# Transformer block: causal attention and code-quantized gated MLP, with layer norms

A Trainium2 kernel in Tile, and a series of changes to it. Each change is traced through the code, then its result is given.

The kernel normalizes 2048 rows of `x`, forms rotary Q and K and plain V for 16 heads in DRAM tiles, and runs causal attention on numbered steps that call `load_block`, `maxima`, `probabilities`, `weighted` and `total`. From step 0 on, matmuls of the generator `rest()` (the remaining Q, K and V work, then the first four output-projection row tiles) are mixed in, and `chain` fixes the order of all TensorE matmuls of this phase. Operands are split into a high and a low part whose products are summed in PSUM; the vector, scalar and GpSimd engines do the splits, exponentials and sums, and `load` issues every DMA from the sync queue. Tiles of one tag share the slots in `SLOTS` or the banks in `BANKS`, and a slot passes on when every access to its tile is done. The last part looks up gate, up and down weights from codes, multiplies, normalizes and adds the residual.

## The inputs

The reference program's inputs, by name, type and shape:

~~~text
L0_attn_hidden_states: float32 [1, 2048, 1024]
L0_attn_Wq: float32 [1024, 1024]
L0_attn_Wk: float32 [1024, 1024]
L0_attn_Wv: float32 [1024, 1024]
L0_attn_Wo: float32 [1024, 1024]
L0_ffn_gate_codes: int32 [2752, 1024]
L0_ffn_gate_scales: float32 [2752, 16]
L0_ffn_up_codes: int32 [2752, 1024]
L0_ffn_up_scales: float32 [2752, 16]
L0_ffn_down_codes: int32 [1024, 2752]
L0_ffn_down_scales: float32 [1024, 43]
~~~

## The kernel

This version passes the check below.

~~~python
from functools import partial
import numpy as np
import concourse.bass as bass
import concourse.tile as tile
from concourse import mybir
from concourse._compat import with_exitstack
from concourse.masks import make_identity
F32 = mybir.dt.float32
FR = mybir.dt.float32r
BF = mybir.dt.bfloat16
I32 = mybir.dt.int32
AF = mybir.ActivationFunctionType
ALU = mybir.AluOpType
AX = mybir.AxisListType
PSUM = bass.MemoryType.PSUM
DRAM = bass.MemoryType.DRAM
S = 2048
E = 1024
D = 64
I = 2752
P = 128
KE = E // P
NT = S // P
NC = S // 512
NIT = 22
EPS = 1e-5
BESIDE = 4
NEWX = 7
EARLY = 1000
STEP = 4
PACE = 3.35
MOST = 6
LAG = 2
AHEAD = 18
LOADS = 4
MASK = -1.0e9
L0 = (0.30380719900131226, -1.0)
L2 = (0.1301555633544922, 0.2558603286743164)
L4 = (0.09966795146465302, 0.11423042416572571)
L6 = (0.09105003625154495, 0.09105003625154495)
L8 = (0.08134990185499191, 0.07958029955625534)
L10 = (0.0918029397726059, 0.06250642240047455)
L12 = (0.12190717458724976, -0.046918854117393494)
L14 = (0.2770431637763977, -0.9393021464347839)
def it_cols(it):
    return 256 if it < NIT - 1 else 128
@with_exitstack
def block_kernel(ctx, tc, x, wq, wk, wv, wo, gu_codes, gu_scales, d_codes, d_scales, cos_sin, out):
    nc = tc.nc
    V, A, G, T = nc.vector, nc.scalar, nc.gpsimd, nc.tensor
    load = nc.sync.dma_start
    const = ctx.enter_context(tc.tile_pool(name="const", bufs=1))
    small = ctx.enter_context(tc.tile_pool(name="small", bufs=4))
    dram = ctx.enter_context(tc.tile_pool(name="dram", bufs=1, space=DRAM))
    sb = ctx.enter_context(tc.tile_pool(name="sb", bufs=1))
    ps = ctx.enter_context(tc.tile_pool(name="ps", bufs=1, space=PSUM))
    SLOTS = {"hd": (7, 8), "w": (3, 8), "xc": (4, 8), "pa": (6, 8), "pb": (2, 4), "f4": (4, 4), "pw": (3, 4), "t2": (3, 2), "ol": (1, 2)}
    BANKS = {"F": 1, "S": 3, "T": 1, "O": 1, "L": 2}
    BANK_ORDER = ("F", "S", "S", "S", "T", "O", "L", "L")
    def f32(ap):
        return ap.bitcast(F32)
    def slot(tag, shape, dtype, name):
        assert int(np.prod(shape[1:])) * 4 <= SLOTS[tag][1] * 1024, (tag, shape)
        return sb.tile(shape, dtype, tag=tag, name=name, bufs=SLOTS[tag][0])
    def bank(tag, name="bk"):
        return ps.tile([P, 512], F32, tag=tag, name=name, bufs=BANKS[tag])
    turn = [0, 0]
    def any_bank():
        turn[0] += 1
        return bank(BANK_ORDER[turn[0] % 8])
    def aside_bank():
        turn[1] += 1
        return bank("TLOL"[turn[1] % 4], "pt")
    made = slot("t2", [P, P], F32, "made")
    make_identity(nc, made)
    ident_r = const.tile([P, P], FR, name="ident_r")
    V.tensor_copy(ident_r, made)
    ident = f32(ident_r)
    masks = []
    for name, pattern, mult in (("mask_q", -1, 1), ("mask_k", 1, -1)):
        mf = slot("t2", [P, P], F32, "mask_f")
        G.memset(mf, 0.0)
        G.affine_select(out=mf, in_=mf, compare_op=ALU.is_ge, fill=MASK, base=0, pattern=[[pattern, P]], channel_multiplier=mult)
        masks.append(const.tile([P, P], FR, name=name))
        V.tensor_copy(masks[-1], mf)
    mask_q, mask_k = masks
    ones_l = const.tile([P, P], FR, name="ones_l")
    G.memset(f32(ones_l[:, :D]), 0.0)
    G.memset(f32(ones_l[:, D:]), 1.0)
    nhalf = const.tile([P, 1], F32, name="nhalf")
    G.memset(nhalf, -0.5)
    bias_of = {}
    for ab in (L2, L4, L6, L8, L10, L12, L14):
        bias_of[ab] = const.tile([P, 1], F32, tag=f"b{len(bias_of)}", name="bias")
        G.memset(bias_of[ab], ab[1])
    def after(ins, other):
        dep = mybir.DependencyInfo(mybir.DependencyClass.NoSync, mybir.DependencyReason.DATA)
        tc.add_manual_dep(ins.ins, other.ins.name, dep, reason="pace")
    def mm3(o, w, xx, first, last):
        r = T.matmul(o, lhsT=w[:, 0], rhs=xx[:, 0], start=first, stop=False)
        T.matmul(o, lhsT=w[:, 0], rhs=xx[:, 1], start=False, stop=False)
        T.matmul(o, lhsT=w[:, 1], rhs=xx[:, 0], start=False, stop=last)
        return r
    def split(hi, lo, src):
        A.copy(hi, src)
        V.tensor_tensor(lo, src, f32(hi), ALU.subtract)
    def ln_stats(row):
        st = small.tile([P, 2, 6], F32, tag="st", name="st")
        for i in range(2):
            V.bn_stats(st[:, i, :], row[i])
        mv = small.tile([P, 2], F32, tag="mv", name="mv")
        V.bn_aggr(mv, st.rearrange("p a b -> p (a b)"))
        ve = small.tile([P, 1], F32, tag="ve", name="ve")
        V.tensor_scalar(ve, mv[:, 1:2], EPS, None, ALU.add)
        rs = small.tile([P, 1], F32, tag="rs", name="rs")
        G.tensor_tensor(rs, ve, nhalf, ALU.pow)
        nb = small.tile([P, 1], F32, tag="nb", name="nb")
        V.tensor_scalar(nb, mv[:, 0:1], rs, -1.0, ALU.mult, ALU.mult)
        return mv[:, 0:1], rs, nb
    def halves(row):
        return row[:, :512], row[:, 512:]
    def normalize(dst, src, stats):
        A.activation(dst, src, AF.Identity, bias=stats[2], scale=stats[1])
    def transposed(row, tiles, cs):
        for g in range(0, KE, 4):
            pt = aside_bank().rearrange("p (k n) -> p k n", k=4)
            for k in range(4):
                T.transpose(pt[:, k], row[:, (g + k) * P : (g + k + 1) * P], ident)
            for k in range(0, 4, 2):
                d = tiles[(g + k) // 2]
                split(d[:, 0, :, cs], d[:, 1, :, cs], pt[:, k : k + 2])
    xd = [dram.tile([P, 4, 2, 2, 512], F32, tag=f"xd{c}", name=f"xd{c}") for c in range(NC)]
    yd = [dram.tile([P, E], F32, tag=f"yd{t}", name=f"yd{t}") for t in range(NT)]
    qs = [dram.tile([P, 2, S], F32, tag=f"qs{m}", name=f"qs{m}") for m in range(KE)]
    ks = [dram.tile([P, 2, S], F32, tag=f"ks{m}", name=f"ks{m}") for m in range(KE)]
    vs = [dram.tile([S, 2, P], F32, tag=f"vs{m}", name=f"vs{m}") for m in range(KE)]
    at = [dram.tile([E, 512], F32, tag=f"at{c}", name=f"at{c}") for c in range(NC)]
    x1d = dram.tile([S, E], F32, tag="x1d", name="x1d")
    ind = [[dram.tile([P, 2, 2, 512], F32, tag=f"ind{g}_{k}", name=f"ind{g}_{k}") for k in range(NIT)] for g in range(2)]
    def prep_w(w, m, scale, tag="w"):
        wf = slot("f4", [P, KE, P], F32, "wf")
        load(wf, w[:, m * P : (m + 1) * P].rearrange("(k p) n -> p k n", p=P))
        n = KE // 2 if tag == "pb" else KE
        parts = []
        for k0 in range(0, KE, n):
            t = slot(tag, [P, 2, n, P], FR, "w")
            for k in range(0, n, STEP):
                src, hi, lo = wf[:, k0 + k : k0 + k + STEP], t[:, 0, k : k + STEP], t[:, 1, k : k + STEP]
                A.activation(hi, src, AF.Copy, scale=scale)
                if m > 1:
                    V.scalar_tensor_tensor(lo, src, scale, f32(hi), ALU.mult, ALU.subtract)
                else:
                    if scale != 1.0:
                        G.tensor_scalar(src, src, scale, 0.0, ALU.mult, ALU.add)
                    G.tensor_tensor(lo, src, f32(hi), ALU.subtract)
            parts += [t[:, :, k, :] for k in range(n)]
        return parts
    def make_x(c):
        tiles = [slot(("pa", "xc", "hd", "xc")[c], [P, 2, 2, 512], FR, "xr") for _ in range(4)]
        for t in range(4):
            r = (4 * c + t) * P
            xt = slot("hd" if c == 0 or t == 3 else "pw", [P, E], F32, "xt")
            load(xt, x[r : r + P, :])
            mean, rs, _ = ln_stats(halves(xt))
            V.tensor_scalar(xt, xt, mean, rs, ALU.subtract, ALU.mult)
            transposed(xt, tiles, slice(t * P, (t + 1) * P))
        for kp in range(4):
            load(xd[c][:, kp], f32(tiles[kp]))
        return tiles
    def load_x(c):
        tiles = []
        for kp in range(4):
            tiles.append(slot("xc", [P, 2, 2, 512], FR, "xc"))
            load(f32(tiles[kp]), xd[c][:, kp])
        return tiles
    def prep_qkv(m, tags=("w", "w", "w")):
        return [prep_w(w, m, sc, tag) for w, sc, tag in zip((wq, wk, wv), (0.125, 1.0, 1.0), tags)]
    GAP = object()
    def qkv(m, c, ws, xs, ramp=False):
        cs = slice(c * 512, (c + 1) * 512)
        tab = slot("f4", [P, 2, 512], F32, "tab")
        load(tab, cos_sin[:, :, cs])
        for n in range(3):
            w = ws[n]
            o = bank("S" if ramp and n != 1 else "F", "qkv")
            for k in range(KE):
                xx = xs[k // 2][:, :, k % 2, :]
                yield T.matmul(o, lhsT=w[k][:, 0], rhs=xx[:, 0], start=k == 0, stop=False)
                yield T.matmul(o, lhsT=w[k][:, 0], rhs=xx[:, 1], start=False, stop=False)
                yield T.matmul(o, lhsT=w[k][:, 1], rhs=xx[:, 0], start=False, stop=k == KE - 1)
            t1 = slot("t2", [P, 512], F32, "t1")
            A.copy(t1, o)
            if n == 2:
                yield GAP
                pv = bank("F", "pv").rearrange("p (t n) -> p t n", t=4)
                for t in range(4):
                    yield T.transpose(pv[:, t, :], t1[:, t * P : (t + 1) * P], ident)
                vo = slot("f4", [P, 4, 2, 2, D], FR, "vo")
                src = pv.rearrange("p t (a d) -> p t a d", a=2)
                for a in range(2):
                    split(vo[:, :, a, 0, :], vo[:, :, a, 1, :], src[:, :, a, :])
                load(vs[m][cs].rearrange("(t p) a n -> p t (a n)", p=P), f32(vo.rearrange("p t a l d -> p t (a l d)")))
            else:
                sh = slot("t2", [P, 512], F32, "sh")
                V.stream_shuffle(sh, t1, [i ^ 1 for i in range(32)])
                V.tensor_tensor(t1, o, tab[:, 0, :], ALU.mult)
                G.tensor_tensor(sh, sh, tab[:, 1, :], ALU.mult)
                G.tensor_tensor(t1, t1, sh, ALU.add)
                hl = slot("f4", [P, 2, 512], FR, "hl")
                split(hl[:, 0, :], hl[:, 1, :], t1)
                load((qs, ks)[n][m][:, :, cs], f32(hl))
            yield GAP
    def early(f, *args):
        tc.trace_state.cur_priority -= EARLY
        r = f(*args)
        tc.trace_state.cur_priority += EARLY
        return r
    xs = [early(make_x, 0)]
    first = [early(prep_qkv, 0), prep_qkv(1, ("pa", "pa", "pb"))]
    def new_x(c):
        xs.append(early(make_x, c))
    def both(*steps):
        for m, c in steps:
            for _ in qkv(m, c, first[m], xs[c], ramp=True):
                pass
    new_x(1)
    both((0, 0), (1, 0))
    new_x(2)
    both((0, 1), (1, 1))
    new_x(3)
    both((0, 2), (0, 3), (1, 2), (1, 3))
    last = KE - 1
    order = [(h, J) for h in range(2 * last) for J in range(NC)]
    order += [(h, J) for J in range(NC) for h in (2 * last, 2 * last + 1)]
    units, chunks, begin = [], [], {}
    for h, J in order:
        begin[h, J] = len(units)
        units += [(h, J, kb) for kb in range(4 * J + 4)]
        chunks += [(h, J, j, i) for j in range(4) for i in range(J + 1)]
    kv_of, q_of, q_free, pw_of, of, done = {}, {}, [], [], {}, set()
    def head_room():
        ka, kb = slot("hd", [P, S], FR, "ka"), slot("hd", [P, S], FR, "kb")
        va, vb = slot("hd", [P, NT, P], FR, "va"), slot("pa", [P, NT, P], FR, "vb")
        G.memset(f32(kb[:D]), 0.0)
        G.memset(f32(kb[:1]), 1.0)
        G.memset(f32(vb[:, :, D:]), 1.0)
        return ka, kb, va, vb
    def load_block(h, J):
        m, r, cs = h // 2, h % 2 * D, slice(J * 512, J * 512 + 512)
        assert (m, J) in done, (h, J, step, spent)
        if h < 2 and J == 0:
            kv_of[h] = head_room()
        ka, kb, va, vb = kv_of[h % 2]
        for a in range(2):
            load(f32(ka[a * D : (a + 1) * D, cs]), ks[m][r : r + D, a, cs])
        load(f32(kb[D:, cs]), ks[m][r : r + D, 0, cs])
        if len(q_free) < 4 and not any(free for _, free in q_free):
            two = slot("pa", [P, 2, 2, 512], FR, "q")
            G.memset(f32(two[:D, :, 1]), 0.0)
            for i in range(2):
                q_free.append([two[:, i], True])
        entry = next(e for e in q_free if e[1])
        entry[1] = False
        q_of[h, J] = entry
        q = entry[0]
        for a in range(2):
            load(f32(q[a * D : (a + 1) * D, 0]), qs[m][r : r + D, 0, cs])
        load(f32(q[D:, 1]), qs[m][r : r + D, 1, cs])
        ts = slice(4 * J, 4 * J + 4)
        load(f32(va[:, ts]), vs[m][cs, h % 2, :].rearrange("(t p) n -> p t n", p=P))
        load(f32(vb[:, ts, :D]), vs[m][cs, h % 2, :D].rearrange("(t p) n -> p t n", p=P))
    tail = []
    def chain(mm):
        if tail:
            after(mm, tail[-1])
        tail[:] = [mm]
        return mm
    mx_of, later = {}, []
    def maxima(h, J, j, i):
        q, ka = q_of[h, J][0], kv_of[h % 2][0]
        b, e = i * 512, min(i * 512 + 512, (4 * J + j + 1) * P)
        diag = i == J
        s = bank("T", "mx")[:, : e - b]
        chain(T.matmul(s, lhsT=q[:, 0, j * P : (j + 1) * P], rhs=ka[:, b:e], start=True, stop=not diag))
        if diag:
            chain(T.matmul(s[:, e - b - P :], lhsT=ident_r, rhs=mask_q, start=False, stop=True))
        if (j, i) == (0, 0):
            mx_of[h, J] = small.tile([P, 4, 4], F32, tag="mxs", name="mxs")[:, :, : J + 1]
        mx = mx_of[h, J]
        V.tensor_reduce(mx[:, j, i : i + 1], s, AX.X, ALU.max, negate=True)
        if (j, i) == (3, J):
            nm = small.tile([P, 4], FR, tag="nm", name="nm")
            if J:
                V.tensor_reduce(nm, mx, AX.X, ALU.min)
            else:
                V.tensor_copy(nm, mx.rearrange("p a b -> p (a b)"))
            def row():
                r = bank("T", "row")
                for jj in range(4):
                    chain(T.matmul(r[:1, jj * P : (jj + 1) * P], lhsT=nm[:, jj : jj + 1], rhs=ident_r, start=jj == 0, stop=jj == 3))
                A.copy(q[:1, 1], r[:1])
            later.append((1, row))
    def columns_of(J, kb):
        j0 = max(0, kb - 4 * J)
        return slice(j0 * P, 512), slice(j0 * P, j0 * P + P) if kb >= 4 * J else None
    def probabilities(u, h, J, kb):
        q, (ka, kb_, _, _) = q_of[h, J][0], kv_of[h % 2]
        cs, diag = columns_of(J, kb)
        ks_ = slice(kb * P, kb * P + P)
        s = bank("S", "s")
        chain(T.matmul(s[:, cs], lhsT=ka[:, ks_], rhs=q[:, 0, cs], start=True, stop=False))
        chain(T.matmul(s[:, cs], lhsT=kb_[:, ks_], rhs=q[:, 1, cs], start=False, stop=diag is None))
        if diag:
            chain(T.matmul(s[:, diag], lhsT=ident_r, rhs=mask_k, start=False, stop=True))
        if kb == 4 * J + 3:
            q_of[h, J][1] = True
        A.activation(s[:, cs], s[:, cs], AF.Exp)
        if len(pw_of) < 4:
            if len(pw_of) % 2 == 0:
                two = slot(("hd", "pa")[len(pw_of) // 2], [P, 2, 2, 512], FR, "pw")
                room = [two[:, 0], two[:, 1]]
            pw_of.extend(room)
        pw = pw_of[u % 4]
        split(pw[:, 0, cs], pw[:, 1, cs], s[:, cs])
        if kb == 0:
            of[h, J] = bank("O", "o"), bank("L", "l"), slot("pw", [P, 2, 512], F32, "acc")
        acc = of[h, J][2][:, 0]
        if kb == 0:
            G.tensor_copy(acc, f32(pw[:, 0]))
        else:
            G.tensor_tensor(acc[:, cs], acc[:, cs], f32(pw[:, 0, cs]), ALU.add)
    def weighted(u, h, J, kb):
        o, ls, acc = of[h, J]
        _, _, va, vb = kv_of[h % 2]
        cs, _ = columns_of(J, kb)
        pw = pw_of[u % 4]
        end = kb == 4 * J + 3
        chain(T.matmul(o[:, cs], lhsT=va[:, kb], rhs=pw[:, 0, cs], start=kb == 0, stop=end))
        chain(T.matmul(ls[:, cs], lhsT=vb[:, kb], rhs=pw[:, 1, cs], start=kb == 0, stop=False))
        if not end:
            return
        y = acc[:D, 1]
        A.copy(y, o[D:, :])
        V.tensor_tensor(y, o[:D, :], y, ALU.add)
        a2 = slot("pb", [P, 2, 512], FR, "a2")
        split(a2[:, 0], a2[:, 1], acc[:, 0])
        def total():
            chain(T.matmul(ls, lhsT=ones_l, rhs=a2[:, 0], start=False, stop=False))
            chain(T.matmul(ls, lhsT=ones_l, rhs=a2[:, 1], start=False, stop=True))
            V.tensor_tensor(y, ls[:D, :], y, ALU.add)
            r = acc[:D, 0]
            V.reciprocal(r, ls[D:, :])
            G.tensor_tensor(y, y, r, ALU.mult)
            load(at[J][h * D : (h + 1) * D, :], y)
            done.add(("at", h, J))
        later.append((4, total))
    def prep_wo(k, tag):
        wf = slot("f4", [P, E], F32, "wof")
        load(wf, wo[k * P : (k + 1) * P, :])
        t = slot(tag, [P, 2, E], FR, "wo")
        A.copy(t[:, 0], wf)
        G.tensor_tensor(t[:, 1], wf, f32(t[:, 0]), ALU.subtract)
        return t[:, :, :512], t[:, :, 512:]
    wot = {}
    def project(t, y, beside):
        af = slot("f4", [P, KE, P], F32, "af")
        load(af, at[t // 4][:, t % 4 * P : (t % 4 + 1) * P].rearrange("(k p) n -> p k n", p=P))
        if beside:
            a2 = [slot("f4", [P, KE, P], FR, "a2") for _ in range(2)]
        else:
            a2 = slot("pa" if t % 2 else "hd", [P, 2, KE, P], FR, "a2")
            a2 = [a2[:, 0], a2[:, 1]]
        split(*a2, af)
        yield GAP
        for n in range(2):
            o = bank("F" if beside else "FSS"[(2 * t + n) % 3], "pj")
            for k in range(KE):
                yield T.matmul(o, lhsT=a2[0][:, k], rhs=wot[k][n][:, 0], start=k == 0, stop=False)
                yield T.matmul(o, lhsT=a2[0][:, k], rhs=wot[k][n][:, 1], start=False, stop=False)
                yield T.matmul(o, lhsT=a2[1][:, k], rhs=wot[k][n][:, 0], start=False, stop=k == KE - 1)
            A.copy(y[:, n * 512 : (n + 1) * 512], o)
            yield GAP
    def residual(t, y, xt):
        rows = slice(t * P, (t + 1) * P)
        load(xt, x[rows, :])
        normalize(y, y, ln_stats(halves(y)))
        G.tensor_tensor(xt, xt, y, ALU.add)
        load(x1d[rows, :], xt)
        normalize(y, xt, ln_stats(halves(xt)))
    def project_out(t, beside):
        y = slot("pb" if beside else "pw", [P, E], F32, "y")
        yield from project(t, y, beside)
        residual(t, y, slot("f4" if beside else "pb", [P, E], F32, "x1"))
        load(yd[t], y)
    def rest():
        for m in range(2, KE):
            ws = prep_qkv(m)
            for c in range(NC):
                yield from qkv(m, c, ws, load_x(c))
                done.add((m, c))
        for k in range(KE):
            wot[k] = prep_wo(k, "w" if k < 3 else "xc" if k < KE - 1 else "pa")
        for t in range(BESIDE):
            while not all(("at", h, t // 4) in done for h in range(2 * KE)):
                yield GAP
            yield from project_out(t, True)
    def chunk_place(n):
        h, J, j, i = chunks[n]
        if h == 0:
            return begin[0, J] - 4 - (4 * J + 4) + j * (J + 1) + i
        return n - (4 * J + 6 if h // 2 == last else AHEAD)
    step = spent = 0
    done |= {(m, c) for m in range(2) for c in range(NC)}
    work = {}
    def put(at_step, rank, f, *args):
        work.setdefault(at_step, []).append((rank, len(work), f, args))
    for n, c in enumerate(chunks):
        put(chunk_place(n), 2, maxima, *c)
    for h, J in order:
        put(min(chunk_place(n) for n in range(begin[h, J], begin[h, J] + 4 * J + 4)) - LOADS, 0, load_block, h, J)
    for u, (h, J, kb) in enumerate(units):
        put(u, 1, probabilities, u, h, J, kb)
        put(u + LAG + (kb == 0), 4, weighted, u, h, J, kb)
    fill = rest()
    for step in range(min(work), max(work) + 8):
        for n, f in [e for e in later if e[0] <= 1]:
            f()
        later[:] = [(n - 1, f) for n, f in later if n > 1]
        for rank in range(5):
            if rank == 3 and step >= 0:
                for _ in range(MOST):
                    if spent >= PACE * (step + 1):
                        break
                    mm = next(fill, GAP)
                    if mm is GAP:
                        break
                    chain(mm)
                    spent += 1
            for e in work.get(step, ()):
                if e[0] == rank:
                    e[2](*e[3])
    for _ in fill:
        pass
    x2, x2t = {}, {}
    def new_x2(c, tags):
        x2t[c], x2[c] = [], []
        for tag in tags:
            t = slot(tag, [P, 2, 2, 512], FR, "x2")
            x2t[c].append(t)
            x2[c] += [t[:, :, k] for k in range(2)]
    def columns(t):
        return slice(t % 4 * P, (t % 4 + 1) * P)
    def fill_x2(t):
        y = slot("pw", [P, E], F32, "y")
        load(y, yd[t])
        transposed(y, x2t[t // 4], columns(t))
    def project_now(t):
        for _ in project_out(t, False):
            pass
    def looked_up(codes, s0, s1, rows, tags=None):
        if tags:
            c8, sc = (slot(tag, [P, 512], F32, "cs") for tag in tags)
        else:
            cs = slot("pw", [P, 2, 512], F32, "cs")
            c8, sc = cs[:, 0], cs[:, 1]
        for r in range(0, P, rows):
            load(c8[r : r + rows].bitcast(I32), codes)
        load(sc[:D], s0.partition_broadcast(D))
        load(sc[D:], s1.partition_broadcast(D))
        l0 = slot("ol" if not tags else "t2", [P, 512], F32, "l0")
        V.tensor_scalar(l0, c8.bitcast(I32), L0[0], L0[1], ALU.mult, ALU.add)
        V.tensor_scalar(c8, c8.bitcast(I32), 1.0, -8.0, ALU.mult, ALU.add)
        def line(ab):
            ln = slot("t2", [P, 512], F32, "ln")
            A.activation(ln, c8, AF.Identity, bias=bias_of[ab], scale=ab[0])
            return ln
        mp = slot("f4", [P, 2, 512], F32, "mp")
        m, p = mp[:, 0], mp[:, 1]
        V.tensor_tensor(m, l0, line(L2), ALU.min)
        V.tensor_tensor(m, m, line(L4), ALU.min)
        V.scalar_tensor_tensor(m, line(L6), 0.0, m, ALU.min, ALU.min)
        l8 = line(L8)
        V.tensor_tensor(p, l8, line(L10), ALU.max)
        V.tensor_tensor(p, p, line(L12), ALU.max)
        V.tensor_tensor(p, p, line(L14), ALU.max)
        V.scalar_tensor_tensor(m, p, 0.0, m, ALU.max, ALU.add)
        V.tensor_tensor(m, m, sc, ALU.mult)
        return m
    def gate_up_weights(it, tags=None):
        w = it_cols(it)
        wt = [slot(tag, [P, 2, 4, w], FR, "wt") for tag in ("hd", "pa" if it % 2 else "hd")]
        kk = 512 // w
        def columns_of(k0):
            n = kk * w
            off = it * KE * 256 + k0 * w
            t = wt[k0 // 4][:, :, k0 % 4 : k0 % 4 + kk, :]
            m = looked_up(
                gu_codes[:, off : off + n], gu_scales[0:1, off : off + n], gu_scales[1:2, off : off + n], P, tags
            )
            split(t[:, 0].rearrange("p k n -> p (k n)"), t[:, 1].rearrange("p k n -> p (k n)"), m)
        return (it, wt, w), [partial(columns_of, k0) for k0 in range(0, KE, kk)]
    for t in range(BESIDE, NEWX):
        project_now(t)
    new_x2(0, ["hd"] * 4)
    new_x2(1, ["pa"] * 4)
    fills = list(range(8))
    now, steps = gate_up_weights(0, ("ol", "t2"))
    todo = [now]
    for t in range(NEWX, NT):
        project_now(t)
        if fills:
            fill_x2(fills.pop(0))
        if t >= 10 and steps:
            steps.pop(0)()
    new_x2(2, ["w"] * 3 + ["pa"])
    new_x2(3, ["xc"] * 4)
    for t in fills + list(range(8, NT)):
        fill_x2(t)
    def gate_up(it, wt, w, c):
        g = any_bank()
        hl = slot("pb", [P, 2, 512], FR, "hl")
        def product(o, a):
            for k in range(KE):
                mm3(o, wt[k // 4][:, :, k % 4, a : a + P], x2[c][k], k == 0, k == KE - 1)
        product(g, 0)
        rows = P if w == 256 else D
        inter, hi = f32(hl[:rows, 1, :]), hl[:rows, 0, :]
        if w == 256:
            u = any_bank()
            product(u, P)
        else:
            u = f32(hi)
            A.copy(u, g[D:P, :])
        A.activation(inter, g[:rows], AF.Silu)
        V.tensor_tensor(inter, u, inter, ALU.mult)
        split(hi, hl[:rows, 1, :], inter)
        load(ind[c // 2][it][:rows, c % 2], f32(hl[:rows]))
    for it in range(NIT):
        if it < NIT - 2:
            for c in range(NC):
                gate_up(*todo[it], c)
        if it + 1 < NIT:
            now, steps = gate_up_weights(it + 1)
            todo.append(now)
            for step in steps:
                step()
    for c in (1, 0, 2, 3):
        for it in todo[NIT - 2 :]:
            gate_up(*it, c)
    WD_TAGS = (
        ["pa"] * 4 + ["w"] * 3 + ["pa"] + ["xc"] * 3,
        ["pa", "xc"] + ["pa"] * 4 + ["w"] * 3 + ["pa", "xc"],
    )
    LAST = 4
    SECOND = 16
    XT_TAGS = ["f4"] * 4 + ["pb"] * 2 + ["pw"] * 2
    wd = {}
    def down_weights(n, kt):
        ns = slice(n * 512, (n + 1) * 512)
        if kt % 2 == 0:
            t = slot(WD_TAGS[n][kt // 2], [P, 2, 2, 512], FR, "wd")
            wd[n, kt], wd[n, kt + 1] = t[:, :, 0], t[:, :, 1]
        t = wd[n, kt]
        rows = P if kt < NIT - 1 else D
        b1 = min(2 * kt + 1, 42)
        m = looked_up(
            d_codes[kt * P : kt * P + rows, ns], d_scales[2 * kt : 2 * kt + 1, ns], d_scales[b1 : b1 + 1, ns], rows
        )
        if rows == P:
            split(t[:, 0], t[:, 1], m)
        else:
            A.copy(t[:, 0], m)
            V.tensor_tensor(t[D:, 0], m[D:], f32(t[D:, 0]), ALU.subtract)
    def load_inter(g, kt):
        t = slot("hd", [P, 2, 2, 512], FR, "it")
        if kt < NIT - 1:
            load(f32(t), ind[g][kt])
        else:
            for a in range(2):
                load(f32(t[a * D : (a + 1) * D]), ind[g][kt][:D])
        return t
    def down(o, it_, w, tt, first, last):
        i = it_[:, tt // 4, :, tt % 4 * P : (tt % 4 + 1) * P]
        if not last:
            mm3(o, i, w, first, False)
        else:
            T.matmul(o, lhsT=i[:, 0], rhs=w[:, 0], start=False, stop=False)
            T.matmul(o, lhsT=i[:, 1], rhs=w[:, 0], start=False, stop=True)
    def keep(t, o, n):
        if t % 4 == 0:
            kept.setdefault(n, []).append(slot(("hd", "xc")[n], [P, 4, 512], F32, "kept"))
        return A.copy(kept[n][t // 4][:, t % 4], o)
    def finish(t, left, right):
        xt = slot(XT_TAGS[t % 8], [P, E], F32, "xt")
        load(xt, x1d[t * P : (t + 1) * P, :])
        _, rs, nb = ln_stats((left, right))
        for src, h in ((right, slice(512, E)), (left, slice(0, 512))):
            A.activation(xt[:, h], xt[:, h], AF.Identity, bias=nb)
            V.scalar_tensor_tensor(xt[:, h], src, rs, xt[:, h], ALU.mult, ALU.add)
            load(out[t * P : (t + 1) * P, h], xt[:, h])
    kept = {}
    last = None
    left = [(n, kt) for n in range(2) for kt in range(NIT)]
    def make(upto):
        while left and 2 * NIT - len(left) < upto:
            down_weights(*left.pop(0))
    for n in range(2):
        for g in range(2):
            os = [any_bank() for _ in range(8)]
            final = n == 1 and g == 1
            its = []
            for kt in range(NIT):
                if (n, g) == (0, 0):
                    make(kt + 1)
                elif (n, g) == (0, 1):
                    with tc.issue_after(last.ins):
                        make(NIT + min(4 + kt, SECOND))
                it_ = load_inter(g, kt)
                if final and kt >= NIT - LAST:
                    its.append(it_)
                    continue
                for tt in range(8):
                    down(os[tt], it_, wd[n, kt], tt, kt == 0, kt == NIT - 1)
            for tt in range(8):
                t = 8 * g + tt
                for i, it_ in enumerate(its):
                    kt = NIT - LAST + i
                    down(os[tt], it_, wd[n, kt], tt, False, kt == NIT - 1)
                if final:
                    finish(t, kept[0][t // 4][:, t % 4], os[tt])
                else:
                    last = keep(t, os[tt], n)
            if (n, g) == (0, 1):
                with tc.issue_after(last.ins):
                    make(2 * NIT)
            if (n, g) == (1, 0):
                for t in range(8):
                    finish(t, *(kept[i][t // 4][:, t % 4] for i in range(2)))
def _tables():
    a = (np.arange(0, D, 2, dtype=np.float32) / np.float32(D)).astype(np.float64)
    inv = np.float32(1.0) / (10000.0**a).astype(np.float32)
    ang = (np.arange(S, dtype=np.float32)[:, None] * inv[None, :]).astype(np.float64)
    rep = lambda f: np.ascontiguousarray(np.tile(np.repeat(f(ang).astype(np.float32), 2, axis=1).T, (2, 1)))
    return rep(np.cos), rep(np.sin)
def _gate_up(gate, up):
    parts = []
    for it in range(NIT):
        s = slice(it * P, min((it + 1) * P, I))
        parts.append(np.concatenate([gate[s], up[s]], axis=0))
    return parts
def kernel(**inputs):
    import concourse.bacc as bacc
    from concourse.bass_utils import run_bass_kernel_spmd
    g = {k[3:]: np.asarray(v) for k, v in inputs.items()}
    codes = _gate_up(g["ffn_gate_codes"], g["ffn_up_codes"])
    scales = _gate_up(g["ffn_gate_scales"], g["ffn_up_scales"])
    gu_codes = np.concatenate([c.T.reshape(KE, P, -1).transpose(1, 0, 2).reshape(P, -1) for c in codes], axis=1)
    gu_scales = np.concatenate([s.T.reshape(KE, 2, -1).transpose(1, 0, 2).reshape(2, -1) for s in scales], axis=1)
    arrays = {
        "x": g["attn_hidden_states"].reshape(S, E),
        "wq": g["attn_Wq"],
        "wk": g["attn_Wk"],
        "wv": g["attn_Wv"],
        "wo": g["attn_Wo"],
        "gu_codes": gu_codes,
        "gu_scales": gu_scales,
        "d_codes": g["ffn_down_codes"].T,
        "d_scales": g["ffn_down_scales"].T,
        "cos_sin": np.stack(_tables(), axis=1),
    }
    arrays = {k: np.ascontiguousarray(v) for k, v in arrays.items()}
    nc = bacc.Bacc("TRN2", target_bir_lowering=False, num_devices=1)
    args = [nc.dram_tensor(f"in_{k}", v.shape, mybir.dt.from_np(v.dtype), kind="ExternalInput").ap() for k, v in arrays.items()]
    out = nc.dram_tensor("out_0", (S, E), F32, kind="ExternalOutput").ap()
    with tile.TileContext(nc, schedule_with_timeline_sim=True) as tc:
        block_kernel(tc, *args, out)
    r = run_bass_kernel_spmd(nc, [{f"in_{k}": v for k, v in arrays.items()}], core_ids=[0])
    return r.results[0]["out_0"].reshape(1, S, E)
~~~

## The check

Each version is built for the chip and then run in the instruction-level simulator with its race detector on. The run must end, and the outputs must be finite and agree with the reference within bounds. A version can fail by a data race (a PSUM bank conflict among them), a semaphore race, a deadlock, NaN or inf, wrong values, a read of memory that it has not written, or a refusal by the build. The simulator fills memory that was never written with NaN and refuses most reads of bytes that still belong to an earlier tile. Tile gives a tile its slot at its first write; tiles of one tag take their slots in the order in which the code first writes them, while other ready work may be reordered; a deadlock over slots is found when the kernel is built.

## Change 1, to the kernel above

~~~diff
--- before.py
+++ after.py
@@ -31,8 +31,8 @@
 PACE = 3.35
 MOST = 6
 LAG = 2
-AHEAD = 18
-LOADS = 4
+AHEAD = 20
+LOADS = 8
 MASK = -1.0e9
 L0 = (0.30380719900131226, -1.0)
 L2 = (0.1301555633544922, 0.2558603286743164)
@@ -135,6 +135,8 @@
     ks = [dram.tile([P, 2, S], F32, tag=f"ks{m}", name=f"ks{m}") for m in range(KE)]
     vs = [dram.tile([S, 2, P], F32, tag=f"vs{m}", name=f"vs{m}") for m in range(KE)]
     at = [dram.tile([E, 512], F32, tag=f"at{c}", name=f"at{c}") for c in range(NC)]
+    sums = [[dram.tile([2 * KE, 512], F32, tag=f"sm{a}{c}", name=f"sm{a}{c}") for c in range(NC)] for a in range(2)]
+    rcp = [dram.tile([2 * KE, 512], F32, tag=f"rc{c}", name=f"rc{c}") for c in range(NC)]
     x1d = dram.tile([S, E], F32, tag="x1d", name="x1d")
     ind = [[dram.tile([P, 2, 2, 512], F32, tag=f"ind{g}_{k}", name=f"ind{g}_{k}") for k in range(NIT)] for g in range(2)]
     def prep_w(w, m, scale, tag="w"):
@@ -176,7 +178,7 @@
     def prep_qkv(m, tags=("w", "w", "w")):
         return [prep_w(w, m, sc, tag) for w, sc, tag in zip((wq, wk, wv), (0.125, 1.0, 1.0), tags)]
     GAP = object()
-    def qkv(m, c, ws, xs, ramp=False):
+    def qkv(m, c, ws, xs, ramp=False, following=None):
         cs = slice(c * 512, (c + 1) * 512)
         tab = slot("f4", [P, 2, 512], F32, "tab")
         load(tab, cos_sin[:, :, cs])
@@ -190,6 +192,8 @@
                 yield T.matmul(o, lhsT=w[k][:, 1], rhs=xx[:, 0], start=False, stop=k == KE - 1)
             t1 = slot("t2", [P, 512], F32, "t1")
             A.copy(t1, o)
+            if following:
+                following[n] = prep_w((wq, wk, wv)[n], m + 1, (0.125, 1.0, 1.0)[n])
             if n == 2:
                 yield GAP
                 pv = bank("F", "pv").rearrange("p (t n) -> p t n", t=4)
@@ -203,7 +207,7 @@
             else:
                 sh = slot("t2", [P, 512], F32, "sh")
                 V.stream_shuffle(sh, t1, [i ^ 1 for i in range(32)])
-                V.tensor_tensor(t1, o, tab[:, 0, :], ALU.mult)
+                V.tensor_tensor(t1, t1, tab[:, 0, :], ALU.mult)
                 G.tensor_tensor(sh, sh, tab[:, 1, :], ALU.mult)
                 G.tensor_tensor(t1, t1, sh, ALU.add)
                 hl = slot("f4", [P, 2, 512], FR, "hl")
@@ -254,7 +258,7 @@
         for a in range(2):
             load(f32(ka[a * D : (a + 1) * D, cs]), ks[m][r : r + D, a, cs])
         load(f32(kb[D:, cs]), ks[m][r : r + D, 0, cs])
-        if len(q_free) < 4 and not any(free for _, free in q_free):
+        if len(q_free) < 6 and not any(free for _, free in q_free):
             two = slot("pa", [P, 2, 2, 512], FR, "q")
             G.memset(f32(two[:D, :, 1]), 0.0)
             for i in range(2):
@@ -348,12 +352,10 @@
             chain(T.matmul(ls, lhsT=ones_l, rhs=a2[:, 0], start=False, stop=False))
             chain(T.matmul(ls, lhsT=ones_l, rhs=a2[:, 1], start=False, stop=True))
             V.tensor_tensor(y, ls[:D, :], y, ALU.add)
-            r = acc[:D, 0]
-            V.reciprocal(r, ls[D:, :])
-            G.tensor_tensor(y, y, r, ALU.mult)
+            V.tensor_tensor(y, y, ls[D:, :], ALU.divide)
             load(at[J][h * D : (h + 1) * D, :], y)
             done.add(("at", h, J))
-        later.append((4, total))
+        later.append((3, total))
     def prep_wo(k, tag):
         wf = slot("f4", [P, E], F32, "wof")
         load(wf, wo[k * P : (k + 1) * P, :])
@@ -370,6 +372,11 @@
         else:
             a2 = slot("pa" if t % 2 else "hd", [P, 2, KE, P], FR, "a2")
             a2 = [a2[:, 0], a2[:, 1]]
+        rt = slot("f4" if not beside else "pw", [P, KE, P], F32, "rt")
+        for a in range(2):
+            one = rcp[t // 4][:, t % 4 * P : (t % 4 + 1) * P].rearrange("(k a) n -> a k n", a=2)[a : a + 1]
+            load(rt[a * D : (a + 1) * D], one.to_broadcast([D, KE, P]))
+        V.tensor_tensor(af, af, rt, ALU.mult)
         split(*a2, af)
         yield GAP
         for n in range(2):
@@ -393,11 +400,13 @@
         residual(t, y, slot("f4" if beside else "pb", [P, E], F32, "x1"))
         load(yd[t], y)
     def rest():
+        ws = prep_qkv(2)
         for m in range(2, KE):
-            ws = prep_qkv(m)
+            following = [None] * 3
             for c in range(NC):
-                yield from qkv(m, c, ws, load_x(c))
+                yield from qkv(m, c, ws, load_x(c), following=following if c == NC - 1 and m < KE - 1 else None)
                 done.add((m, c))
+            ws = following
         for k in range(KE):
             wot[k] = prep_wo(k, "w" if k < 3 else "xc" if k < KE - 1 else "pa")
         for t in range(BESIDE):
@@ -408,7 +417,7 @@
         h, J, j, i = chunks[n]
         if h == 0:
             return begin[0, J] - 4 - (4 * J + 4) + j * (J + 1) + i
-        return n - (4 * J + 6 if h // 2 == last else AHEAD)
+        return n - AHEAD
     step = spent = 0
     done |= {(m, c) for m in range(2) for c in range(NC)}
     work = {}
~~~

The change starts score maxima and block loads earlier, allows a third q tile, preloads the next head pair's weights, divides in `total`, and scales `af` by `rcp` in `project`. Two things are to be checked: whether every element of `rcp` that `project` loads has been written, and whether `load_block` refills `kv_of[h % 2]` only after the last reader of the columns it overwrites.

`rcp` occurs in its declaration and in the load of `rt`, so `project` reads it without a write. Block (13, 3) is units 544 to 559 and reads columns 0 to 511 of `kv_of[1]`; `load_block` for (15, 0) runs at 564 - 28 = 536 and overwrites them. Both faults spoil values in a run, and the build must place every tile first.

At step 36, `load_block` for (1, 3) finds (0, 3), (1, 0), (1, 1) and (1, 2) still taken and creates a third q tile. The 6 pa slots then hold three q tiles, two `vb` and one `pw`; `wot[7]` needs a seventh.

`total` of (15, 0) runs at step 572, and the k = 7 matmuls of `project` for t = 0 enter the chain at step 576. The q tiles serve (14, 2) until 595, (14, 3) until 623 and (15, 3) until 639; `vb` and `pw` serve to the end. So the k = 7 matmul waits for `wot[7]`, `wot[7]` waits for a pa slot, and each slot waits for matmuls behind that one in the chain.

Verdict: it deadlocks.

Result: the version deadlocked.

~~~text
DeadlockException: Deadlock detected!
Tile cs_16120 (needed by I-16122, InstDMACopy from kernel.py::476) is waiting for a slot of tag 'ol' of pool 'sb' (bufs=1); all of that tag's slots are held by cs_15976.
Tile ln_15988 (needed by I-15989, InstActivation from kernel.py::484) is waiting for a slot of tag 't2' of pool 'sb' (bufs=3); all of that tag's slots are held by cs_15977, l0_15981, ln_15985.
Tile wo_13516 (needed by I-13517, InstTensorCopy from kernel.py::363) is waiting for a slot of tag 'pa' of pool 'sb' (bufs=6); all of that tag's slots are held by pw_1876, q_1711, q_1729, q_2611, vb_1704, vb_2100.
Tile af_14234 (needed by I-14235, InstDMACopy from kernel.py::369) is waiting for a slot of tag 'f4' of pool 'sb' (bufs=4); all of that tag's slots are held by a2_13972, a2_13973, wof_13514, x1_14204.
[cut]
~~~

## Change 2, to the kernel above

~~~diff
--- before.py
+++ after.py
@@ -31,7 +31,7 @@
 PACE = 3.35
 MOST = 6
 LAG = 2
-AHEAD = 18
+AHEAD = (16, 16, 18, 20)
 LOADS = 4
 MASK = -1.0e9
 L0 = (0.30380719900131226, -1.0)
@@ -55,8 +55,8 @@
     sb = ctx.enter_context(tc.tile_pool(name="sb", bufs=1))
     ps = ctx.enter_context(tc.tile_pool(name="ps", bufs=1, space=PSUM))
     SLOTS = {"hd": (7, 8), "w": (3, 8), "xc": (4, 8), "pa": (6, 8), "pb": (2, 4), "f4": (4, 4), "pw": (3, 4), "t2": (3, 2), "ol": (1, 2)}
-    BANKS = {"F": 1, "S": 3, "T": 1, "O": 1, "L": 2}
-    BANK_ORDER = ("F", "S", "S", "S", "T", "O", "L", "L")
+    BANKS = {"F": 1, "S": 3, "T": 2, "O": 1, "L": 1}
+    BANK_ORDER = ("F", "S", "S", "S", "T", "T", "O", "L")
     def f32(ap):
         return ap.bitcast(F32)
     def slot(tag, shape, dtype, name):
@@ -135,6 +135,8 @@
     ks = [dram.tile([P, 2, S], F32, tag=f"ks{m}", name=f"ks{m}") for m in range(KE)]
     vs = [dram.tile([S, 2, P], F32, tag=f"vs{m}", name=f"vs{m}") for m in range(KE)]
     at = [dram.tile([E, 512], F32, tag=f"at{c}", name=f"at{c}") for c in range(NC)]
+    sums = [[dram.tile([2 * KE, 512], F32, tag=f"sm{a}{c}", name=f"sm{a}{c}") for c in range(NC)] for a in range(2)]
+    rcp = [dram.tile([2 * KE, 512], F32, tag=f"rc{c}", name=f"rc{c}") for c in range(NC)]
     x1d = dram.tile([S, E], F32, tag="x1d", name="x1d")
     ind = [[dram.tile([P, 2, 2, 512], F32, tag=f"ind{g}_{k}", name=f"ind{g}_{k}") for k in range(NIT)] for g in range(2)]
     def prep_w(w, m, scale, tag="w"):
@@ -176,7 +178,7 @@
     def prep_qkv(m, tags=("w", "w", "w")):
         return [prep_w(w, m, sc, tag) for w, sc, tag in zip((wq, wk, wv), (0.125, 1.0, 1.0), tags)]
     GAP = object()
-    def qkv(m, c, ws, xs, ramp=False):
+    def qkv(m, c, ws, xs, ramp=False, following=None):
         cs = slice(c * 512, (c + 1) * 512)
         tab = slot("f4", [P, 2, 512], F32, "tab")
         load(tab, cos_sin[:, :, cs])
@@ -190,6 +192,8 @@
                 yield T.matmul(o, lhsT=w[k][:, 1], rhs=xx[:, 0], start=False, stop=k == KE - 1)
             t1 = slot("t2", [P, 512], F32, "t1")
             A.copy(t1, o)
+            if following:
+                following[n] = prep_w((wq, wk, wv)[n], m + 1, (0.125, 1.0, 1.0)[n])
             if n == 2:
                 yield GAP
                 pv = bank("F", "pv").rearrange("p (t n) -> p t n", t=4)
@@ -203,7 +207,7 @@
             else:
                 sh = slot("t2", [P, 512], F32, "sh")
                 V.stream_shuffle(sh, t1, [i ^ 1 for i in range(32)])
-                V.tensor_tensor(t1, o, tab[:, 0, :], ALU.mult)
+                V.tensor_tensor(t1, t1, tab[:, 0, :], ALU.mult)
                 G.tensor_tensor(sh, sh, tab[:, 1, :], ALU.mult)
                 G.tensor_tensor(t1, t1, sh, ALU.add)
                 hl = slot("f4", [P, 2, 512], FR, "hl")
@@ -299,7 +303,7 @@
                 for jj in range(4):
                     chain(T.matmul(r[:1, jj * P : (jj + 1) * P], lhsT=nm[:, jj : jj + 1], rhs=ident_r, start=jj == 0, stop=jj == 3))
                 A.copy(q[:1, 1], r[:1])
-            later.append((1, row))
+            later.append((2, row))
     def columns_of(J, kb):
         j0 = max(0, kb - 4 * J)
         return slice(j0 * P, 512), slice(j0 * P, j0 * P + P) if kb >= 4 * J else None
@@ -336,7 +340,7 @@
         pw = pw_of[u % 4]
         end = kb == 4 * J + 3
         chain(T.matmul(o[:, cs], lhsT=va[:, kb], rhs=pw[:, 0, cs], start=kb == 0, stop=end))
-        chain(T.matmul(ls[:, cs], lhsT=vb[:, kb], rhs=pw[:, 1, cs], start=kb == 0, stop=False))
+        chain(T.matmul(ls[:, cs], lhsT=vb[:, kb], rhs=pw[:, 1, cs], start=kb == 0, stop=end))
         if not end:
             return
         y = acc[:D, 1]
@@ -362,6 +366,13 @@
         G.tensor_tensor(t[:, 1], wf, f32(t[:, 0]), ALU.subtract)
         return t[:, :, :512], t[:, :, 512:]
     wot = {}
+    def reciprocals(J):
+        both = slot("ol", [P, 2, D], F32, "sums")
+        for a in range(2):
+            load(both[:, a], sums[a][J].rearrange("h (a b) -> (h a) b", b=D))
+        V.tensor_tensor(both[:, 0], both[:, 0], both[:, 1], ALU.add)
+        V.reciprocal(both[:, 0], both[:, 0])
+        load(rcp[J].rearrange("h (a b) -> (h a) b", b=D), both[:, 0])
     def project(t, y, beside):
         af = slot("f4", [P, KE, P], F32, "af")
         load(af, at[t // 4][:, t % 4 * P : (t % 4 + 1) * P].rearrange("(k p) n -> p k n", p=P))
@@ -370,6 +381,11 @@
         else:
             a2 = slot("pa" if t % 2 else "hd", [P, 2, KE, P], FR, "a2")
             a2 = [a2[:, 0], a2[:, 1]]
+        rt = slot("f4" if not beside else "pw", [P, KE, P], F32, "rt")
+        for a in range(2):
+            one = rcp[t // 4][:, t % 4 * P : (t % 4 + 1) * P].rearrange("(k a) n -> a k n", a=2)[a : a + 1]
+            load(rt[a * D : (a + 1) * D], one.to_broadcast([D, KE, P]))
+        V.tensor_tensor(af, af, rt, ALU.mult)
         split(*a2, af)
         yield GAP
         for n in range(2):
@@ -393,22 +409,26 @@
         residual(t, y, slot("f4" if beside else "pb", [P, E], F32, "x1"))
         load(yd[t], y)
     def rest():
+        ws = prep_qkv(2)
         for m in range(2, KE):
-            ws = prep_qkv(m)
+            following = [None] * 3
             for c in range(NC):
-                yield from qkv(m, c, ws, load_x(c))
+                yield from qkv(m, c, ws, load_x(c), following=following if c == NC - 1 and m < KE - 1 else None)
                 done.add((m, c))
+            ws = following
         for k in range(KE):
             wot[k] = prep_wo(k, "w" if k < 3 else "xc" if k < KE - 1 else "pa")
         for t in range(BESIDE):
             while not all(("at", h, t // 4) in done for h in range(2 * KE)):
                 yield GAP
+            if t % 4 == 0:
+                reciprocals(t // 4)
             yield from project_out(t, True)
     def chunk_place(n):
         h, J, j, i = chunks[n]
         if h == 0:
             return begin[0, J] - 4 - (4 * J + 4) + j * (J + 1) + i
-        return n - (4 * J + 6 if h // 2 == last else AHEAD)
+        return n - (4 * J + 6 if h // 2 == last else AHEAD[J])
     step = spent = 0
     done |= {(m, c) for m in range(2) for c in range(NC)}
     work = {}
@@ -455,6 +475,8 @@
         load(y, yd[t])
         transposed(y, x2t[t // 4], columns(t))
     def project_now(t):
+        if t % 4 == 0:
+            reciprocals(t // 4)
         for _ in project_out(t, False):
             pass
     def looked_up(codes, s0, s1, rows, tags=None):
~~~

The change regroups the PSUM banks, sets AHEAD per J, preloads weights, and adds `reciprocals`, whose result scales `af` in `project`. Two things are to be checked: whether `sums` is written before `reciprocals` loads it, and whether the single L bank is released by `total` before the next block's first `weighted` matmul in the chain needs it.

`sums` is declared and then loaded in `reciprocals`, while `total` still stores only to `at[J]`. `sums[a][J]` therefore has no writer, and a run would read unwritten bytes there. The build assigns slots and banks before any run, so the second place is met first.

`BANKS` gives L one bank. Block (0, 0) is units 0 to 3. Its last `weighted` call is at step 3 + LAG = 5, and `later.append((4, total))` puts `total` at step 9, where two chained matmuls into `ls` and the vector reads behind them end its use. Block (0, 1) starts at unit 4, so its first `weighted` call is at 4 + LAG + 1 = 7 and makes the first write to its own `ls`.

`chain` sets the matmul of step 7 ahead of those of step 9. The step-7 matmul waits for the L bank. The bank is held by the `ls` of (0, 0) until `total` has used it. The matmuls of `total` wait behind the step-7 matmul. Two live `ls` tiles need two banks, and there is one.

Verdict: it deadlocks.

Result: the version deadlocked.

~~~text
DeadlockException: Deadlock detected!
Tile cs_16200 (needed by I-16202, InstDMACopy from kernel.py::489) is waiting for a slot of tag 'ol' of pool 'sb' (bufs=1); all of that tag's slots are held by cs_16056.
Tile xc_2327 (needed by I-2328, InstDMACopy from kernel.py::176) is waiting for a slot of tag 'xc' (without tag= or offset=, a tile's tag is its name) of pool 'sb' (bufs=4); all of that tag's slots are held by xc_1850, xc_1852, xc_1854, xc_1856.
Tile l_1927 (needed by I-2012, InstMatmult from kernel.py::343) is waiting for a slot of tag 'L' of pool 'ps' (bufs=1); all of that tag's slots are held by l_1823.
If the tiles on a line above must be live at the same time, raise bufs= for their tag or give some of them another tag.
  line 697, in kernel: with tile.TileContext(nc, schedule_with_timeline_sim=True) as tc:
~~~

## Change 3, to the kernel above

~~~diff
--- before.py
+++ after.py
@@ -254,7 +254,7 @@
         for a in range(2):
             load(f32(ka[a * D : (a + 1) * D, cs]), ks[m][r : r + D, a, cs])
         load(f32(kb[D:, cs]), ks[m][r : r + D, 0, cs])
-        if len(q_free) < 4 and not any(free for _, free in q_free):
+        if len(q_free) < 6 and not any(free for _, free in q_free):
             two = slot("pa", [P, 2, 2, 512], FR, "q")
             G.memset(f32(two[:D, :, 1]), 0.0)
             for i in range(2):
@@ -353,7 +353,7 @@
             G.tensor_tensor(y, y, r, ALU.mult)
             load(at[J][h * D : (h + 1) * D, :], y)
             done.add(("at", h, J))
-        later.append((4, total))
+        later.append((3, total))
     def prep_wo(k, tag):
         wf = slot("f4", [P, E], F32, "wof")
         load(wf, wo[k * P : (k + 1) * P, :])
~~~

The change raises the limit on `q_free` from four entries to six and queues `total` three steps after the last `weighted` instead of four. Two things are to be checked: whether the pa slots suffice for every q tile that `load_block` creates beside `vb`, `pw` and `wot[7]`, and whether `total` is issued after the last `weighted` matmul into its `ls`.

A q entry is taken in `load_block` and freed at the block's last `probabilities` call. Head 0 takes four entries. Heads 1 to 13 load AHEAD + LOADS = 22 steps before a block's first unit, and the blocks of a head below 14 end at offsets 3, 11, 23 and 39. Loading J = 1 finds the previous head's J = 2 and 3 and its own J = 0 taken; J = 2 finds the previous J = 3 and its own 0 and 1; J = 3, at offset 2, finds its own 0 to 2. The last pair peaks at four too, at steps 554, 562 and 566. Two q tiles suffice, so pa holds two `vb`, two q and one `pw`, and `wot[7]` gets the sixth slot.

For a block ending at unit e, the last `weighted` is at step e + 2 and `total` opens step e + 5. `chain` keeps that order, and the Trainium skill's TensorE page has matmuls complete in program order. The next block's `ls` uses the second L bank at e + 4; the one after writes no earlier than e + 8.

Verdict: it passes the check.

Result: the version passed the check.

## Change 4, on top of change 3

This one passes the check and is taken as given; a later change starts from it.

~~~diff
--- before.py
+++ after.py
@@ -135,6 +135,8 @@
     ks = [dram.tile([P, 2, S], F32, tag=f"ks{m}", name=f"ks{m}") for m in range(KE)]
     vs = [dram.tile([S, 2, P], F32, tag=f"vs{m}", name=f"vs{m}") for m in range(KE)]
     at = [dram.tile([E, 512], F32, tag=f"at{c}", name=f"at{c}") for c in range(NC)]
+    sums = [[dram.tile([2 * KE, 512], F32, tag=f"sm{a}{c}", name=f"sm{a}{c}") for c in range(NC)] for a in range(2)]
+    rcp = [dram.tile([2 * KE, 512], F32, tag=f"rc{c}", name=f"rc{c}") for c in range(NC)]
     x1d = dram.tile([S, E], F32, tag="x1d", name="x1d")
     ind = [[dram.tile([P, 2, 2, 512], F32, tag=f"ind{g}_{k}", name=f"ind{g}_{k}") for k in range(NIT)] for g in range(2)]
     def prep_w(w, m, scale, tag="w"):
@@ -176,7 +178,7 @@
     def prep_qkv(m, tags=("w", "w", "w")):
         return [prep_w(w, m, sc, tag) for w, sc, tag in zip((wq, wk, wv), (0.125, 1.0, 1.0), tags)]
     GAP = object()
-    def qkv(m, c, ws, xs, ramp=False):
+    def qkv(m, c, ws, xs, ramp=False, following=None):
         cs = slice(c * 512, (c + 1) * 512)
         tab = slot("f4", [P, 2, 512], F32, "tab")
         load(tab, cos_sin[:, :, cs])
@@ -254,7 +256,7 @@
         for a in range(2):
             load(f32(ka[a * D : (a + 1) * D, cs]), ks[m][r : r + D, a, cs])
         load(f32(kb[D:, cs]), ks[m][r : r + D, 0, cs])
-        if len(q_free) < 6 and not any(free for _, free in q_free):
+        if len(q_free) < 4 and not any(free for _, free in q_free):
             two = slot("pa", [P, 2, 2, 512], FR, "q")
             G.memset(f32(two[:D, :, 1]), 0.0)
             for i in range(2):
~~~

## Change 5, to the kernel above

~~~diff
--- before.py
+++ after.py
@@ -353,7 +353,7 @@
             G.tensor_tensor(y, y, r, ALU.mult)
             load(at[J][h * D : (h + 1) * D, :], y)
             done.add(("at", h, J))
-        later.append((4, total))
+        later.append((3, total))
     def prep_wo(k, tag):
         wf = slot("f4", [P, E], F32, "wof")
         load(wf, wo[k * P : (k + 1) * P, :])
~~~

The change queues `total` three steps after the last `weighted` of a block instead of four. Two things are to be checked: whether the chained matmuls of `total` come after every `weighted` matmul into the same `ls` and after the split into `a2`, and whether the earlier `done` mark still follows the store to `at[J]` that `project` reads.

For a block ending at unit e, `put(u + LAG + (kb == 0), 4, weighted, u, h, J, kb)` places the last `weighted` at step e + 2, and that call also issues `split(a2[:, 0], a2[:, 1], acc[:, 0])`. The queued entry counts down at e + 3 and e + 4 and is called at the start of e + 5. `chain` keeps this order on TensorE, where the Trainium skill's TensorE page has matmuls complete in program order, and the read of `a2` waits for the split that wrote it. Of the two L banks, the next block takes the second at e + 4; the block after it writes `ls` no earlier than e + 8, behind `total`.

Inside `total`, `load(at[J][h * D : (h + 1) * D, :], y)` stands before `done.add(("at", h, J))`. `rest` starts `project_out` once all 16 heads are marked, at step 567 + 5 = 572 for J = 0, so the load of `af` follows every store to `at[0]` in code and waits on that DRAM tile's writes. The last `total` runs at 644, inside a loop that ends at 648, before `project_now`.

Verdict: it passes the check.

Result: the version passed the check.

## Change 6, on top of change 4

~~~diff
--- before.py
+++ after.py
@@ -355,7 +355,7 @@
             G.tensor_tensor(y, y, r, ALU.mult)
             load(at[J][h * D : (h + 1) * D, :], y)
             done.add(("at", h, J))
-        later.append((3, total))
+        later.append((4, total))
     def prep_wo(k, tag):
         wf = slot("f4", [P, E], F32, "wof")
         load(wf, wo[k * P : (k + 1) * P, :])
~~~

The change queues `total` four steps after the last `weighted` of a block instead of three. Two things are to be checked: whether `total` frees its L bank before a later block's `weighted` matmul, ahead of it in the chain, needs that bank, and whether the `pw` and `pb` slots holding `acc` and `a2` stay intact until `total` has read them.

For a block ending at unit e, the last `weighted` is at step e + 2, and an entry queued with 4 is called at the start of step e + 6. The next block's first `weighted` is at e + 4 and takes the second of the two L banks. The block after starts at least four units later, so its first `weighted` is at e + 8 or later. One of the tightest cases is (14, 0), (15, 0), (14, 1): `total` of (14, 0) at 569, and the first `weighted` of (14, 1) at 571. The bank's last matmuls stand ahead of the matmul that needs it.

`acc` of (13, 3), (14, 0) and (15, 0) is first written at 544, 560 and 564, which fills the 3 pw slots; (14, 1) needs one at 568, after `total` of (13, 3) at 565. `a2` of (14, 0) is written at 565 and read at the start of 569; the next `a2` is written at rank 4 of 569, so one pb slot serves them and the other serves `y` of `project_out`. A slot passes on only after its tile's last access, so `total` reads `acc` and `a2` intact.

Verdict: it passes the check.

Result: the version passed the check.
